# A change to a kernel

A Trainium2 kernel in raw Bass. Each change is traced through the code before it is run; then its result is given, and at the end why.

## The inputs

From the reference program:

~~~python
kernel_name = 'mk_decoder_preln_d1_seqx_r8_9f9217'
~~~

The reference program's inputs, by name, type and shape:

~~~text
x: float32 [128, 64, 128]
ctx_1024: float32 [128, 64, 128]
mask_Bx1xSxS2_bf0: bool [128, 1, 64, 64]
L0_attn_qkv_w: float32 [384, 128]
L0_attn_qkv_b: float32 [384]
L0_attn_out_w: float32 [128, 128]
L0_attn_out_b: float32 [128]
L0_xattn_wq_w: float32 [128, 128]
L0_xattn_wq_b: float32 [128]
L0_xattn_wk_w: float32 [128, 128]
L0_xattn_wk_b: float32 [128]
L0_xattn_wv_w: float32 [128, 128]
L0_xattn_wv_b: float32 [128]
L0_xattn_wo_w: float32 [128, 128]
L0_xattn_wo_b: float32 [128]
L0_xattn_ln_g: float32 [128]
L0_xattn_ln_b: float32 [128]
L0_ffn_centroids: float32 [8, 128]
L0_ffn_ln_g: float32 [8, 128]
L0_ffn_ln_b: float32 [8, 128]
L0_ffn_w1: float32 [8, 512, 128]
L0_ffn_b1: float32 [8, 512]
L0_ffn_w2: float32 [8, 128, 512]
L0_ffn_b2: float32 [8, 128]
~~~

## The kernel

This version passes the check below. Parts that the changes do not touch are left out, as marked.

~~~python
from contextlib import ExitStack
import numpy as np
import concourse.bass as bass
from concourse import mybir
FP32 = mybir.dt.float32
F32R = mybir.dt.float32r
BF16 = mybir.dt.bfloat16
I32 = mybir.dt.int32
U32 = mybir.dt.uint32
ALU = mybir.AluOpType
ACT = mybir.ActivationFunctionType
AX = mybir.AxisListType
P = 128
D = 128
H, HD = 16, 8
# ... lines 16 to 18 left out
E, F = 8, 512
FC = F // P
EPS = 1e-5
NEG = -1.0e30
RB = 8
# ... lines 24 to 32 left out
    def done(self, name):
        assert self.names[self.next] == name, (self.names[self.next], name)
        self.next = (self.next + 1) % len(self.names)
        return self.sem, 1
class Stage:
    def __init__(self, name, pieces, total, sem):
        self.piece = {}
        for p in pieces.split("|"):
            steps = Steps(sem(f"{name}_{p.split()[0]}"), p, total)
            self.piece.update({step: steps for step in p.split()})
    def done(self, name):
        return self.piece[name].done(name)
class Group:
    def __init__(self, c, it=None):
        self.c, self.it = c, it
        self.n = c if it is None else it * 2 + c
        self.half = c // 2 if it is None else it + c // 2
        self.par = c % 2
    def back(self, k):
        return Group(self.c - k, self.it)
    def within(self, total):
        return self.it is not None or 0 <= self.c < total
class Block:
    def __init__(self, c, it=None, step=0):
        self.c, self.it, self.step = c, it, step
        self.n = c if it is None else it * step + c
        self.half = c // 2 if it is None else it * (step // 2) + c // 2
        self.quarter = c // 4 if it is None else it * (step // 4) + c // 4
        self.turn = c // RB if it is None or step < RB else it * (step // RB) + c // RB
    def within(self, total):
        return self.it is not None or 0 <= self.c < total
    def on(self, k):
        return Block(self.c + k, self.it, self.step)
class Waits:
    passed = None
def wait_for(eng, sem, v, alone=False):
    if not isinstance(v, int):
        eng.wait_ge(sem, v)
        if alone or eng.engine in (mybir.EngineType.Pool, mybir.EngineType.SP):
# ... lines 72 to 74 left out
def wait(eng, steps, n, name, alone=False):
    if isinstance(steps, Stage):
        steps = steps.piece[name]
    wait_for(eng, steps.sem, steps.at(n, name), alone)
def wait_dma(eng, sems, g, count=1):
    wait_for(eng, sems[g.par], (g.half + 1) * (16 * count))
def decoder_kernel(nc, x, ctx, mask, wself, wcross, bcol, brow, cent, w1t, lngb, b1c, w2t, b2r,
# ... lines 82 to 84 left out
    NT = T // P
    NG = NT // J
    CAP = T + P
    NBLK = NT + E
# ... lines 89 to 94 left out
    with es:
        def sb(name, shape, dt=FP32):
            return es.enter_context(nc.sbuf_tensor(name, shape, dt))
        def two(name, shape, dt=FP32):
            return [sb(f"{name}_{i}", shape, dt) for i in range(2)]
# ... lines 100 to 108 left out
        cf = sb("cf", [P, 4 * SQ + D + P + 4 + 4 + E + NT + P + NBLK])
# ... lines 110 to 114 left out
        identf = cf[:, o:o + P]
# ... lines 116 to 124 left out
        blkno = cf[:, o:o + NBLK]
# ... lines 126 to 137 left out
        w1 = sb("w1", [P, E, F])
# ... lines 139 to 144 left out
        xin = two("xin", [P, J, D])
        xn = two("xn", [P, J, D])
        xT = sb("xT", [P, TG])
        t1 = two("t1_", [P, TG])
        t2 = two("t2_", [P, TG])
# ... lines 150 to 155 left out
        qst = two("qst", [P, 4, TG], F32R)
        qex = sb("qex", [P, 4, 4, TG], F32R)
        kst = two("kst", [P, 4, 2 * J, P], F32R)
        qz = two("qz", [P, 2 * J, P], F32R)
        kex = two("kex", [P, 4, TG], F32R)
        vau = two("vau", [P, J, H, 32])
        mx = sb("mx", [P, J, H])
        mt = sb("mt", [P, J, 4, 2, 4], BF16)
        prob = two("prob", [P, 512])
        ot = sb("ot", [P, J, 4, 2, 2, 16])
        rd = sb("rd", [P, J, 4, 2, 2])
        on = sb("on", [P, J, 2, 2, 4, HD])
        ont = two("ont", [P, J, 2, 2, 32])
        xr = two("xr", [P, J, D])
        cin = two("cin", [P, J, D])
        cxT = sb("cxT", [P, TG])
        x1 = two("x1", [P, J, D])
# ... lines 173 to 178 left out
        r2s = two("r2s", [P, J, 2, D])
        y1 = sb("y1", [P, J, D])
        yn = sb("yn", [P, J, D])
        pay = two("pay", [P, J, ROW])
        xp = sb("xp", [P, J, D])
        xpT = sb("xpT", [P, TG])
        stat = {s: sb(f"stat_{s}", [P, J, 6]) for s in "LTURQ"}
        mv = {s: sb(f"mv_{s}", [P, J, 2]) for s in "LTURQ"}
        ve = {s: sb(f"ve_{s}", [P, J]) for s in "LTURQ"}
        rs = {s: sb(f"rs_{s}", [P, J]) for s in "LTURQ"}
        nb = {s: sb(f"nb_{s}", [P, J]) for s in "LTU"}
        rc = sb("rc", [P, J])
        rm = sb("rm", [P, J])
        mx8 = sb("mx8", [P, J, 8])
        ix8 = sb("ix8", [P, J, 8], U32)
        idf = sb("idf", [P, J])
        ohb = sb("ohb", [P, J, E], BF16)
        ea = sb("ea", [P, J])
        ea1 = sb("ea1", [P, J])
        cnt = sb("cnt", [P, E])
        rk = sb("rk", [P, J, E])
        slf = sb("slf", [P, J])
        sli = two("sli", [P, J], I32)
        ti = sb("ti", [P, E], I32)
        nbf = sb("nbf", [P, E])
        cum = sb("cum", [P, E])
        geb = sb("geb", [P, NBLK, E])
        gnb = sb("gnb", [P, NBLK, E])
        bex = sb("bex", [P, NBLK])
        bst = sb("bst", [P, NBLK])
        btf = sb("btf", [P, 2, NBLK])
        bti = sb("bti", [P, 2, NBLK], I32)
        pri = sb("pri", [P, E], I32)
        padt = sb("padt", [P, ROW])
        rb = [sb(f"rb{i}", [P, ROW]) for i in range(RB)]
        idi = [sb(f"idi{i}", [P, 1], I32) for i in range(4)]
# ... lines 215 to 227 stand in the diff
        pe_s = stage_steps("pe_scores_for_max", "s0 | s1 | s2 | s3 | m0 m1")
        pe_a = stage_steps("pe_attention", "s0 | s1 | s2 | s3 | p0 | p1 | p2 | p3")
        pe_t = stage_steps("pe_cross", "cT | out | KV | xT | gram | Q2 | R | o2")
        pe_r = stage_steps("pe_route", "xT | aff | rank")
        ac_l = stage_steps("act_norm_x", "n")
        ac_f = stage_steps("act_front", "xT | V0 V1 | qhi | z0 z1 | khi | x0 x1 x2 x3")
        ac_s = stage_steps("act_maxima", "m0 m1 | e1 e2 e3")
        ac_a = stage_steps("act_exp", "e0 | e1 | e2 | e3")
        ac_t = stage_steps("act_cross", "cT | k0 k1 v | n | xT | Q2 | R | z")
        ac_r = stage_steps("act_route", "xT | id ea")
        dv_l = stage_steps("dve_norm_x", "b0 b1 a0 a1")
        dv_f = stage_steps("dve_front", "q1 q2 | k1 k2")
        dv_s = stage_steps("dve_maxima", "m0 | m1 | m2 | m3 | hi lo | e0")
        dv_a = stage_steps("dve_attention", "ot | rd n0 n1 n2 n3 tr")
        dv_t = stage_steps("dve_cross", "x1 b0 b1 a0 a1 | mt | y0 y1 c0 c1 d0 d1")
        dv_r = stage_steps("dve_route", "b0 b1 a0 a1 | c p0 p1 | d0 d1 e0 e1 | cm B | "
                           "g0 g1 i0 i1 idm o0 o1 | al1 al | rk tot pr sl si")
        po_l = stage_steps("pool_norm_x", "eps pow mr nb")
        po_f = stage_steps("pool_front", "qf | qlo | kf | klo")
        po_t = stage_steps("pool_cross", "xb | eps pow mr nb | xnb x1b | eps2 pow2 mr2 nb2 | zg | x2")
        po_r = stage_steps("pool_route", "eps pow | eps2 pow2 | A R C")
        d_x = [sem(f"dma_x{i}") for i in range(2)]
        d_xr = [sem(f"dma_x_again{i}") for i in range(2)]
        d_c = [sem(f"dma_ctx{i}") for i in range(2)]
        d_q = [sem(f"dma_q_stack{i}") for i in range(2)]
        d_k = [sem(f"dma_k_stack{i}") for i in range(2)]
        d_s = [sem(f"dma_scatter{i}") for i in range(2)]
        d_const = sem("dma_constants")
        d_late = sem("dma_late_constants")
        d_mask = sem("dma_mask")
        d_weights = sem("dma_ffn_weights")
        d_pad = sem("dma_pad_rows")
        s_vec = sem("setup_vector")
        s_pool = sem("setup_pool")
        s_pe = sem("setup_tensor")
        s_tab = sem("block_table")
        s_part = sem("setup_bias_parts")
        s_pads = sem("pad_rows_known")
        s_gain = sem("gain_in_weights")
        s_b1 = sem("offset_in_bias")
        s_zero = sem("setup_vector_zeros")
        s_pz = sem("setup_pool_zeros")
        s_mask = sem("setup_mask")
        s_chain = sem("block_table_chain")
# ... lines 272 to 278 stand in the diff
            wait(eng, ffn[kind], n, kind)
        def wait_rows(eng, b):
            wait_for(eng, d_rb[b.c % RB], (b.turn + 1) * 16)
        def wait_out(eng, b):
            wait_for(eng, d_o[b.c % 4], b.quarter * 16)
        block = es.enter_context(nc.Block())
        DEPTH = 5
        FIRST, TOTAL = DEPTH + 2, NG + DEPTH
        QUIET = 2
        LOOPS = (NG - 1 - FIRST) // 2
        def stage(g, back, op, *args):
            if g.back(back).within(NG):
                op(g.back(back), *args)
        def rounds(eng, one, before_last=None, early=None):
            for i in range(FIRST):
                one(Group(i))
                if early:
                    early(i)
            with eng.Fori(0, LOOPS) as it:
                one(Group(FIRST, it))
                one(Group(FIRST + 1, it))
            for i in range(FIRST + 2 * LOOPS, TOTAL + 1):
                if i >= NG + QUIET - 1 and before_last:
                    before_last(i - (NG + QUIET - 1))
                one(Group(i))
        BANK = {
            "x_turned": bank[0],
            "queries": bank[0],
            "values": bank[0],
            "max_scores0": bank[0],
            "max_scores3": bank[0],
            "max_rows0": bank[0],
            "through_output": bank[0],
            "keys": bank[1],
            "max_scores2": bank[1],
            "max_rows1": bank[1],
            "scores3": bank[1],
            "max_scores1": bank[2],
            "ctx_turned": bank[2],
            "values_keys": bank[2],
            "x1_turned": bank[2],
            "x2_turned": bank[2],
            "affinities": bank[2],
            "cross_keys_values": bank[3],
            "scores2": bank[3],
            "cross_queries": bank[3],
            "scores0": bank[4],
            "weighted": bank[4],
            "projected": bank[4],
            "scores1": bank[5],
            "cross_output": bank[6],
            "ranks": bank[6],
# ... lines 331 to 333 left out
        def _(sp):
# ... lines 335 to 339 left out
            def late_loads(i):
# ... lines 341 to 348 left out
                if i < 4:
                    part = slice(i * E // 4, (i + 1) * E // 4)
                    sp.dma_start(w1[:, part, :], w1t[:, part, :]).then_inc(d_weights, 16)
                    sp.dma_start(w2[:, part, :, :], w2t[:, part, :, :]).then_inc(d_weights, 16)
            def load_x(g):
                wait(sp, ac_l, g.n - 2, "n")
                sp.dma_start(xin[g.par][:, :, :],
                             x_rows[bass.ds(g.n * TG, TG), :].rearrange("(j p) d -> p j d", j=J)
                             ).then_inc(d_x[g.par], 16)
            def load_again(g):
                wait(sp, dv_t, g.n - 2, "x1")
                sp.dma_start(xr[g.par][:, :, :],
                             x_rows[bass.ds(g.n * TG, TG), :].rearrange("(j p) d -> p j d", j=J)
                             ).then_inc(d_xr[g.par], 16)
                wait(sp, pe_t, g.n - 2, "cT")
                sp.dma_start(cin[g.par][:, :, :],
                             c_rows[bass.ds(g.n * TG, TG), :].rearrange("(j p) d -> p j d", j=J)
                             ).then_inc(d_c[g.par], 16)
            def stack_q(g):
                if g.it is None and g.n == 0:
                    sp.wait_ge(s_vec, 1)
                    sp.wait_ge(s_pool, 1)
                wait(sp, dv_s, g.n - 2, "e0")
# ... lines 372 to 378 left out
            def stack_k(g):
                if g.it is None and g.n == 0:
# ... lines 381 to 398 left out
            for e in range(E // 2):
                at = nc.sync.value_load(pri[0:1, e:e + 1], min_val=0, max_val=(e + 1) * CAP - P)
                sp.dma_start(rows[bass.ds(at, P), :], padt[:, :]).then_inc(d_pad, 16)
# ... lines 402 to 405 left out
            def fetch(b):
                wait_b(sp, "pool_id", b.n - RB)
                wait_b(sp, "dve_yo", b.n - RB)
                at = nc.sync.value_load(bti[0:1, 1, bass.ds(b.n, 1)], min_val=0, max_val=E * CAP)
                sp.dma_start(rb[b.c % RB][:, :], rows[bass.ds(at, P), :]).then_inc(d_rb[b.c % RB], 16)
            for c in range(RB):
                fetch(Block(c))
            with nc.sync.Fori(1, NBLK // RB) as it:
                for u in range(RB):
                    fetch(Block(u, it, RB))
            for i in range(4):
                sp.wait_ge(d_o[i], 16 * NBLK // RB)
        @block.tensor
        def _(pe):
            mm, tr = nc.tensor.matmul, nc.tensor.transpose
            pe.wait_ge(d_const, 16 * N_CONST)
            pe.wait_ge(s_vec, 2)
            mm(M[0][:, 0:D], bvx[:, :], WO, start=True, stop=True).then_inc(s_pe, 1)
            BEFORE = {
# ... lines 425 to 454 left out
                "cross_keys_values": [(ac_t, "Q2", -2), (ac_a, "e2", -1), (ac_t, "v", -1)],
                "scores2": [(ac_t, "v", 0), (ac_t, "Q2", -2), (ac_a, "e2", -1)],
                "cross_queries": [(ac_a, "e2", 1), (ac_t, "v", 1), (ac_t, "Q2", -1)],
                "scores0": [(dv_t, "x1", -1), (dv_a, "ot", -1), (ac_a, "e0", -1)],
                "weighted": [(ac_a, "e0", 0), (dv_t, "x1", -1), (dv_a, "ot", -1)],
                "projected": [(dv_a, "ot", 0), (ac_a, "e0", 0), (dv_t, "x1", -1)],
                "scores1": [(ac_a, "e1", -1)],
# ... lines 462 to 464 left out
            def free(g, use):
                for stage, name, ahead in BEFORE[use] if g.it is None else BEFORE[use][:1]:
                    wait(pe, stage, g.n + ahead, name)
            def x_turned(g):
                wait(pe, ac_l, g.n, "n")
                free(g, "x_turned")
                for j in range(J):
                    last = tr(BANK["x_turned"][:, j * P:(j + 1) * P], xn[g.par][:, j, :], identf)
                last.then_inc(*pe_f.done("xT"))
            def queries(g):
                wait(pe, ac_f, g.n, "xT")
                free(g, "queries")
                for i, w in enumerate((WQ, WQR)):
                    last = mm(BANK["queries"][:, i * TG:(i + 1) * TG], w, xT[:, :], start=True, stop=True)
                last.then_inc(*pe_f.done("QQ"))
            def keys(g):
                wait(pe, ac_f, g.n, "xT")
                free(g, "keys")
                for i, w in enumerate((WK, WKR)):
                    last = mm(BANK["keys"][:, i * TG:(i + 1) * TG], w, xT[:, :], start=True, stop=True)
                last.then_inc(*pe_f.done("KK"))
            def values(g):
                wait(pe, ac_f, g.n, "xT")
                free(g, "values")
                for j in range(J):
                    last = mm(BANK["values"][:, j * D:(j + 1) * D], xT[:, j * P:(j + 1) * P], WV,
                              start=True, stop=True)
                last.then_inc(*pe_f.done("V"))
            def max_scores(g, k):
# ... lines 494 to 497 left out
                mm(bank_[:, :], ident_b[:, :], negq_b[:, :], start=True, stop=False)
                for j in range(J):
                    for b in range(2):
                        q = 2 * j + b
                        last = mm(bank_[:, 256 * j:256 * j + 256], qz[g.par][strip, q, :],
# ... lines 503 to 505 left out
            def max_rows(g):
                wait(pe, dv_s, g.n, "lo")
                for i in range(2):
                    free(g, f"max_rows{i}")
                    for h_ in range(2):
                        for j in range(J):
                            last = mm(BANK[f"max_rows{i}"][96:104, (2 * h_ + j) * P:(2 * h_ + j + 1) * P],
# ... lines 513 to 515 left out
            def scores(g, k):
                j, c = k // 2, k % 2
                if k == 0:
                    wait_dma(pe, d_k, g, 12)
                    wait(pe, dv_s, g.n, "e0")
# ... lines 521 to 523 left out
                mm(bank_[:, :], ident_b[:, :], negk_b[:, :], start=True, stop=False)
                for r_ in range(2):
                    for b in range(2):
                        q = 2 * j + b
                        last = mm(bank_[:, 256 * r_:256 * r_ + 256], kst[g.par][:, 2 * c + r_, q, :],
# ... lines 529 to 531 left out
            def weighted(g, k):
# ... lines 533 to 537 left out
                for i in range(8):
# ... lines 539 to 541 left out
                    last = mm(o_, vau[g.par][:, j, h, :], prob[k % 2][:, i * SQ:(i + 1) * SQ],
                              start=True, stop=True, tile_position=(0, 32 * (h // 4)))
                last.then_inc(*pe_a.done(f"p{k}"))
            def ctx_turned(g):
                wait_dma(pe, d_c, g)
                free(g, "ctx_turned")
                for j in range(J):
                    last = tr(BANK["ctx_turned"][:, j * P:(j + 1) * P], cin[g.par][:, j, :], identf)
                last.then_inc(*pe_t.done("cT"))
            def projected(g):
                wait(pe, dv_a, g.n, "tr")
                free(g, "projected")
                for j in range(J):
                    last = mm(BANK["projected"][:, j * D:(j + 1) * D],
# ... lines 556 to 558 left out
            def x1_turned(g):
                wait(pe, ac_t, g.n, "n")
                free(g, "x1_turned")
                for j in range(J):
                    last = tr(BANK["x1_turned"][:, j * P:(j + 1) * P], xn1[:, j, :], identf)
                last.then_inc(*pe_t.done("xT"))
            def cross_keys_values(g):
                wait(pe, ac_t, g.n, "cT")
                free(g, "cross_keys_values")
                for j in range(J):
                    o_ = BANK["cross_keys_values"][:, j * 256:(j + 1) * 256]
                    mm(o_, ones_b[:, :], bkv[:, :], start=True, stop=False)
                    last = mm(o_, cxT[:, j * P:(j + 1) * P], wc[:, 1:3, :], start=False, stop=True)
                last.then_inc(*pe_t.done("KV"))
            def cross_queries(g):
                wait(pe, ac_t, g.n, "xT")
                free(g, "cross_queries")
                mm(BANK["cross_queries"][:, 0:TG], wc[:, 0, :], xT1[:, :], start=True, stop=True
                   ).then_inc(*pe_t.done("Q2"))
            def values_keys(g):
                wait(pe, ac_t, g.n, "v")
                free(g, "values_keys")
                for j in range(J):
                    last = mm(BANK["values_keys"][:, j * 256:(j + 1) * 256], v2[:, j, :], k2[:, j, :, :],
                              start=True, stop=True)
                last.then_inc(*pe_t.done("gram"))
            def through_output(g):
                wait(pe, dv_t, g.n, "mt")
                free(g, "through_output")
                for j in range(J):
                    for b in range(2):
                        last = mm(BANK["through_output"][:, (2 * j + b) * D:(2 * j + b + 1) * D],
                                  mt2[:, j, b, :], wc[:, 3, :], start=True, stop=True)
                last.then_inc(*pe_t.done("R"))
            def cross_output(g):
# ... lines 594 to 596 left out
                for j in range(J):
                    last = mm(BANK["cross_output"][:, j * 256:(j + 1) * 256], q2[:, j * P:(j + 1) * P],
                              r2s[g.par][:, j, :, :], start=True, stop=True)
                last.then_inc(*pe_t.done("o2"))
            def x2_turned(g):
                wait(pe, dv_r, g.n, "p1")
                free(g, "x2_turned")
                for j in range(J):
                    last = tr(BANK["x2_turned"][:, j * P:(j + 1) * P], xp[:, j, :], identf)
                last.then_inc(*pe_r.done("xT"))
            def affinities(g):
                wait(pe, ac_r, g.n, "xT")
                free(g, "affinities")
                for j in range(J):
                    last = mm(BANK["affinities"][:, j * E:(j + 1) * E], xpT[:, j * P:(j + 1) * P], cT[:, :],
                              start=True, stop=True)
                last.then_inc(*pe_r.done("aff"))
            def ranks(g):
# ... lines 615 to 617 left out
                for j in range(J + 1):
                    for i in range(min(j + 1, J)):
                        last = mm(bank_[:, j * E:(j + 1) * E], tri_b[:, :] if i == j else ones_b[:, :],
                                  ohb[:, i, :], start=i == 0, stop=i == min(j, J - 1))
                last.then_inc(*pe_r.done("rank"))
            def expert_offsets(part):
# ... lines 624 to 630 left out
                for e in range(part * count, min(E, (part + 1) * count)):
                    for c in range(FC):
                        last = mm(BANK["scores1"][:, e * FC + c:e * FC + c + 1],
                                  w1[:, e, c * P:(c + 1) * P], gb[:, 1, e:e + 1], start=True, stop=True)
# ... lines 635 to 639 left out
                stage(g, 2, weighted, 3)
                stage(g, 3, cross_queries)
                stage(g, 1, max_rows)
                stage(g, 1, ctx_turned)
                stage(g, 3, cross_output)
                stage(g, 0, x_turned)
                stage(g, 4, x2_turned)
                stage(g, 0, queries)
                stage(g, 0, keys)
                stage(g, 2, projected)
                stage(g, 0, values)
                stage(g, 1, cross_keys_values)
                stage(g, 4, affinities)
                stage(g, 1, scores, 0)
                stage(g, 1, scores, 1)
                stage(g, 0, max_scores, 0)
                stage(g, 4, ranks)
                stage(g, 0, max_scores, 1)
                stage(g, 0, max_scores, 2)
                stage(g, 1, scores, 2)
                stage(g, 0, max_scores, 3)
                stage(g, 1, weighted, 0)
                stage(g, 1, values_keys)
                stage(g, 1, weighted, 1)
                stage(g, 1, scores, 3)
                stage(g, 2, x1_turned)
            rounds(nc.tensor, one, expert_offsets)
            wait(pe, dv_r, NG - 1, "tot")
            def expert(b):
                return nc.tensor.value_load(bti[0:1, 0, bass.ds(b.n, 1)], min_val=0, max_val=E - 1)
            def transposed(b):
# ... lines 671 to 691 stand in the diff
                wait_b(pe, "dve_relu", b.n)
                wait_b(pe, "dve_yb", b.n - 1)
                for c in range(FC):
                    last = mm(M[1][:, 0:D], hT[u][:, c, :], w2[:, bass.ds(e, 1), c, :],
                              start=c == 0, stop=c == FC - 1)
                last.then_inc(*ffn["pe_y"].done("pe_y"))
# ... lines 698 to 716 stand in the diff
            transposed(Block(1))
# ... lines 718 to 724 stand in the diff
            def norm_x(g):
                wait(ac, po_l, g.n, "nb")
                wait(ac, pe_f, g.n - 2, "xT")
                for j in range(J):
                    last = act(xn[g.par][:, j, :], xin[g.par][:, j, :], ACT.Identity,
                               bias=nb["L"][:, j:j + 1], scale=rs["L"][:, j:j + 1])
                last.then_inc(*ac_l.done("n"))
            def x_turned(g):
                wait(ac, pe_f, g.n, "xT")
                wait(ac, pe_f, g.n - 1, "QQ")
                wait(ac, pe_f, g.n - 1, "KK")
                wait(ac, pe_f, g.n - 1, "V")
                cp(xT[:, :], BANK["x_turned"][:, 0:TG]).then_inc(*ac_f.done("xT"))
            def values(g):
                wait(ac, pe_f, g.n, "V")
                wait(ac, pe_a, g.n - 2, "p3")
                for b in range(2):
                    cp(vau[g.par][64 * b:64 * b + 64, :, :, 16 * b:16 * b + HD],
                       BANK["values"][64 * b:64 * b + 64, 0:TG].rearrange("p (j h d) -> p j h d", j=J, h=H)
                       ).then_inc(*ac_f.done(f"V{b}"))
            def q_high(g):
                wait(ac, po_f, g.n, "qf")
                wait_dma(ac, d_q, g.back(1), 12)
                cp(qhi[:, :], qf[:, :]).then_inc(*ac_f.done("qhi"))
            def q_padded(g):
                wait(ac, po_f, g.n, "qf")
                wait(ac, pe_s, g.n - 2, "s3")
                qd = qz[g.par][:, :, :].rearrange("p (j b) (c q) -> p j b c q", b=2, c=2)
                qs_ = qf[:, :].rearrange("p (j b q) -> p j b q", j=J, b=2)
                for b in range(2):
                    cp(qd[:, :, b, b, :], qs_[:, :, b, :]).then_inc(*ac_f.done(f"z{b}"))
            def k_high(g):
# ... lines 757 to 759 left out
                for b in range(2):
                    last = cp(diag[:, :, b, b, :],
# ... lines 762 to 769 left out
            def max_rows(g):
                wait_dma(ac, d_q, g, 12)
                wait(ac, ac_s, g.n - 2, "e3")
                wait(ac, dv_s, g.n - 2, "e0")
                for i in range(2):
                    wait(ac, pe_s, g.n, f"m{i}")
                    cp(qst[g.par][96:104, 2 * i:2 * i + 2, :].rearrange("p r t -> p (r t)"),
# ... lines 777 to 790 left out
            def ctx_turned(g):
                wait(ac, pe_t, g.n, "cT")
                wait(ac, pe_t, g.n - 1, "KV")
                cp(cxT[:, :], BANK["ctx_turned"][:, 0:TG]).then_inc(*ac_t.done("cT"))
            def cross_keys_values(g):
# ... lines 796 to 798 left out
                for b in range(2):
                    rows_ = slice(64 * b, 64 * b + 64)
                    cp(k2[rows_, :, b, :], kv[rows_, :, 0, :]).then_inc(*ac_t.done(f"k{b}"))
                cp(v2[:, :, :], kv[:, :, 1, :]).then_inc(*ac_t.done("v"))
# ... lines 803 to 810 left out
            def x1_turned(g):
                wait(ac, pe_t, g.n, "xT")
                wait(ac, pe_t, g.n - 1, "Q2")
                cp(xT1[:, :], BANK["x1_turned"][:, 0:TG]).then_inc(*ac_t.done("xT"))
# ... lines 815 to 819 left out
            def through_output(g):
                wait(ac, pe_t, g.n, "R")
                wait(ac, pe_t, g.n - 2, "o2")
                cp(r2s[g.par][:, :, :, :].rearrange("p j b d -> p (j b d)"), BANK["through_output"][:, :]
# ... lines 824 to 831 left out
            def x2_turned(g):
                wait(ac, pe_r, g.n, "xT")
                wait(ac, pe_r, g.n - 1, "aff")
                cp(xpT[:, :], BANK["x2_turned"][:, 0:TG]).then_inc(*ac_r.done("xT"))
            def exp_affinity(g):
                wait(ac, po_t, g.n, "x2")
                cp(pay[g.par][:, :, C_ID], tokid[:, bass.ds(g.n * J, J)]).then_inc(*ac_r.done("id"))
# ... lines 839 to 851 left out
                stage(g, 4, x2_turned)
                stage(g, 0, q_high)
                stage(g, 0, q_padded)
                stage(g, 0, values)
                stage(g, 0, k_by_head)
                stage(g, 0, k_high)
                stage(g, 1, cross_keys_values)
                stage(g, 1, exp, 0)
                stage(g, 1, exp, 1)
                stage(g, 2, norm_x1)
                stage(g, 3, norm_y)
                stage(g, 4, exp_affinity)
                stage(g, 1, exp, 2)
            ac.wait_ge(d_const, 16 * N_CONST)
            ac.wait_ge(s_vec, 1)
            ac.wait_ge(s_pool, 1)
            rounds(nc.scalar, one)
            ac.wait_ge(d_late, 16 * N_LATE)
            ac.wait_ge(s_pe, 2)
            for e in range(E):
                last = act(w1[:, e, :], w1[:, e, :], ACT.Copy, scale=gb[:, 0, e:e + 1])
            last.then_inc(s_gain, 1)
            ac.wait_ge(s_pads, 1)
            for e in range(E // 2, E):
                at = nc.scalar.value_load(pri[0:1, e:e + 1], min_val=0, max_val=(e + 1) * CAP - P)
                ac.dma_start(rows[bass.ds(at, P), :], padt[:, :]).then_inc(d_pad, 16)
            ac.wait_ge(s_tab, 1)
            ac.wait_ge(s_b1, 1)
            def turned(b):
                wait_b(ac, "pe_xT", b.n)
                wait_b(ac, "pe_h", b.n - 2)
# ... lines 883 to 889 stand in the diff
                               bias=b1[:, bass.ds(e, 1), c])
# ... lines 891 to 910 stand in the diff
            def stats(stage, n, src, key, b, a):
                for j in range(J):
                    v.bn_stats(stat[key][:, j, :], src(j)).then_inc(*stage.done(f"{b}{j}"))
                wait(dv, stage, n, f"{b}1", alone=True)
                for j in range(J):
                    v.bn_aggr(mv[key][:, j, :], stat[key][:, j, :]).then_inc(*stage.done(f"{a}{j}"))
            def stats_x(g):
                wait(dv, po_l, g.n - 1, "nb")
                wait(dv, dv_l, g.n - 1, "a1")
                wait_dma(dv, d_x, g)
                stats(dv_l, g.n, lambda j: xin[g.par][:, j, :], "L", "b", "a")
            def rotate_q(g):
                wait(dv, pe_f, g.n, "QQ")
                wait(dv, po_f, g.n - 1, "qf")
                for i, buf in enumerate((t1, t2)):
                    v.scalar_tensor_tensor(
                        buf[0][:, :].rearrange("p (s t) -> p s t", t=SQ),
                        BANK["queries"][:, i * TG:(i + 1) * TG].rearrange("p (s t) -> p s t", t=SQ),
                        bc[:, i:i + 1], rope[i].unsqueeze(1).broadcast_to((P, 2 * J, SQ)), ALU.add, ALU.mult
                    ).then_inc(*dv_f.done(f"q{i + 1}"))
            def rotate_k(g):
                wait(dv, pe_f, g.n, "KK")
                wait(dv, po_f, g.n - 1, "kf")
                for i, buf in enumerate((t1, t2)):
                    v.scalar_tensor_tensor(
                        buf[1][:, :].rearrange("p (s t) -> p s t", t=SQ),
                        BANK["keys"][:, i * TG:(i + 1) * TG].rearrange("p (s t) -> p s t", t=SQ),
                        bc[:, 2 + i:3 + i], rope[2 + i].unsqueeze(1).broadcast_to((P, 2 * J, SQ)),
                        ALU.add, ALU.mult).then_inc(*dv_f.done(f"k{i + 1}"))
            def row_max(g, k):
# ... lines 941 to 955 left out
            def q_by_head(g):
                wait(dv, ac_s, g.n, "m1")
                wait(dv, pe_a, g.n - 1, "s3")
                v.tensor_scalar(qex[:, :, 0, :], qst[g.par][:, :, :].bitcast(FP32),
                                own4s[:, 0:1], None, ALU.mult).then_inc(*dv_s.done("e0"))
# ... lines 961 to 965 left out
            def divide(g):
# ... lines 967 to 969 left out
                wait(dv, dv_a, g.n - 1, "tr")
                for j in range(J):
                    for b in range(2):
                        v.tensor_tensor(
                            on[:, j, b, :, :, :], ot[:, j, :, :, b, 0:HD].rearrange("p g q d -> p q g d"),
# ... lines 975 to 978 left out
                v.transpose(ont[g.par][:, :, :, :, :].rearrange("p j b q t -> p (j b q t)"),
                            on[:, :, :, :, :, :].rearrange("p j b q g d -> p (j b q g d)")
                            ).then_inc(*dv_a.done("tr"))
# ... lines 982 to 1018 left out
                v.scalar_tensor_tensor(rc[:, :], mv["R"][:, :, 0], -1.0, rs["R"][:, :],
                                       ALU.mult, ALU.mult).then_inc(*dv_r.done("c"))
# ... lines 1021 to 1023 left out
                    v.tensor_scalar(xp[:, j, :], pay[g.par][:, j, 0:D], rs["R"][:, j:j + 1], rc[:, j:j + 1],
                                    ALU.mult, ALU.add).then_inc(*dv_r.done(f"p{j}"))
# ... lines 1026 to 1037 left out
            def choose(g):
                aff = BANK["affinities"][:, 0:J * E].rearrange("p (j e) -> p j e", j=J)
                wait(dv, pe_r, g.n, "aff")
                wait(dv, ac_r, g.n - 1, "ea", alone=True)
                for j in range(J):
                    v.max(mx8[:, j, :], aff[:, j, :]).then_inc(*dv_r.done(f"g{j}"))
                wait(dv, dv_r, g.n, "g1", alone=True)
# ... lines 1045 to 1117 left out
            v.tensor_copy(ident_b[:, :], identf)
# ... lines 1119 to 1129 left out
            v.tensor_scalar(bkv[:, :], part[0][:, :], identf[:, 0:1], None, ALU.mult).then_inc(s_part, 1)
            for i in range(1, 3):
                dv.wait_ge(s_part, 4 + i)
                v.scalar_tensor_tensor(bkv[:, :], part[i][:, :], identf[:, i:i + 1], bkv[:, :],
# ... lines 1134 to 1136 left out
            v.tensor_tensor(BO, M[0][:, 0:D], BO, ALU.add).then_inc(s_vec, 1)
# ... lines 1138 to 1150 left out
            cs = [0]
            def link(ins):
                cs[0] += 1
                ins.then_inc(s_chain, 1)
                dv.wait_ge(s_chain, cs[0])
            wait(dv, dv_r, NG - 1, "tot")
            v.tensor_copy(pri[:, :], cnt[:, :]).then_inc(s_pads, 1)
            link(v.scalar_tensor_tensor(nbf[:, :], iota8, -float(CAP), cnt[:, :], ALU.mult, ALU.add))
            link(v.tensor_scalar(nbf[:, :], nbf[:, :], float(P - 1), None, ALU.add))
            link(v.tensor_copy(ti[:, :], nbf[:, :]))
            link(v.tensor_scalar(ti[:, :], ti[:, :], 7, None, ALU.logical_shift_right))
            link(v.tensor_copy(nbf[:, :], ti[:, :]))
            link(v.tensor_copy(cum[:, :], nbf[:, :]))
            for e in range(1, E):
                link(v.tensor_tensor(cum[:, e:e + 1], cum[:, e - 1:e], cum[:, e:e + 1], ALU.add))
            link(v.tensor_tensor(geb[:, :, :], blkno.unsqueeze(2).broadcast_to((P, NBLK, E)),
                                 cum[:, :].unsqueeze(1).broadcast_to((P, NBLK, E)), ALU.is_ge))
            link(v.tensor_tensor(gnb[:, :, :], geb[:, :, :],
                                 nbf[:, :].unsqueeze(1).broadcast_to((P, NBLK, E)), ALU.mult))
            link(v.tensor_reduce(bex[:, :], geb[:, :, :], AX.X, ALU.add))
            link(v.tensor_reduce(bst[:, :], gnb[:, :, :], AX.X, ALU.add))
            link(v.tensor_tensor(bst[:, :], blkno, bst[:, :], ALU.subtract))
            link(v.tensor_scalar(bst[:, :], bst[:, :], float(P), None, ALU.mult))
            link(v.scalar_tensor_tensor(bst[:, :], bex[:, :], float(CAP), bst[:, :], ALU.mult, ALU.add))
            link(v.tensor_scalar(btf[:, 1, :], bst[:, :], float(E * CAP), None, ALU.min))
            link(v.tensor_scalar(btf[:, 0, :], bex[:, :], float(E - 1), None, ALU.min))
            v.tensor_copy(bti[:, :, :], btf[:, :, :]).then_inc(s_tab, 1)
            def rows_in(b):
                q = b.c % RB
                wait_rows(dv, b)
                wait_b(dv, "pe_xT", b.n - 2)
# ... lines 1182 to 1195 stand in the diff
                                           b1[:, bass.ds(e, 1), c], 0.0, ALU.add, ALU.max)
                last.then_inc(*ffn["dve_relu"].done("dve_relu"))
            def finish(b, e):
                u, q = b.c % 2, b.c % RB
                wait_b(dv, "pe_y", b.n)
                v.tensor_tensor(yb[u][:, :], M[1][:, 0:D], b2[:, bass.ds(e, 1), :], ALU.add
                                ).then_inc(*ffn["dve_yb"].done("dve_yb"))
                wait_b(dv, "dve_yb", b.n)
                wait_b(dv, "pool_base", b.n)
                wait_out(dv, b)
                v.scalar_tensor_tensor(yo[b.c % 4][:, :], yb[u][:, :], rb[q][:, C_AL:C_AL + 1], bs[q][:, :],
                                       ALU.mult, ALU.add).then_inc(*ffn["dve_yo"].done("dve_yo"))
# ... lines 1208 to 1227 stand in the diff
                            b1[:, :, :].rearrange("p e c -> p (e c)"), ALU.add).then_inc(s_b1, 1)
            dv.wait_ge(s_b1, 1)
            for c in range(3):
                rows_in(Block(c))
# ... lines 1232 to 1238 stand in the diff
            def inv_std(stage, n, key, tail=""):
                v.tensor_scalar(ve[key][:, :], mv[key][:, :, 1], EPS, None, ALU.add
                                ).then_inc(*stage.done("eps" + tail))
                wait(po, stage, n, "eps" + tail)
                v.tensor_tensor(rs[key][:, :], ve[key][:, :], half[:, :], ALU.pow
                                ).then_inc(*stage.done("pow" + tail))
            def offset(stage, n, key, tail=""):
                wait(po, stage, n, "pow" + tail)
                v.tensor_tensor(nb[key][:, :], mv[key][:, :, 0], rs[key][:, :], ALU.mult
                                ).then_inc(*stage.done("mr" + tail))
                wait(po, stage, n, "mr" + tail)
                v.tensor_scalar(nb[key][:, :], nb[key][:, :], -1.0, None, ALU.mult
                                ).then_inc(*stage.done("nb" + tail))
            def std_x(g):
                wait(po, dv_l, g.n, "a1")
                wait(po, ac_l, g.n - 1, "n")
                inv_std(po_l, g.n, "L")
                offset(po_l, g.n, "L")
            def q_sum(g):
                wait(po, dv_f, g.n, "q2")
                wait(po, po_f, g.n - 1, "qlo")
                wait(po, ac_f, g.n - 1, "z1")
                wait(po, ac_f, g.n - 1, "qhi")
                v.tensor_tensor(qf[:, :], t1[0][:, :], t2[0][:, :], ALU.add).then_inc(*po_f.done("qf"))
            def q_low(g):
                wait(po, ac_f, g.n, "qhi")
                wait_dma(po, d_q, g.back(1), 12)
                v.tensor_tensor(qlo[:, :], qf[:, :], qhi[:, :].bitcast(FP32), ALU.subtract
                                ).then_inc(*po_f.done("qlo"))
            def k_sum(g):
                wait(po, dv_f, g.n, "k2")
# ... lines 1270 to 1319 left out
            def std_norm(g):
                wait(po, dv_r, g.n, "e1")
# ... lines 1322 to 1324 left out
            def row_scalars(g):
                px = pay[g.par]
                if g.it is None and g.n == 0:
# ... lines 1328 to 1331 left out
                v.tensor_tensor(px[:, :, C_A], rs["R"][:, :], rs["Q"][:, :], ALU.mult
                                ).then_inc(*po_r.done("A"))
                v.tensor_scalar(px[:, :, C_R], rs["R"][:, :], 1.0, None, ALU.add
                                ).then_inc(*po_r.done("R"))
                v.tensor_tensor(px[:, :, C_C], rc[:, :], pen[:, bass.ds(g.n * J, J)], ALU.add
                                ).then_inc(*po_r.done("C"))
            def scatter_rows(g):
# ... lines 1339 to 1343 left out
                for j in range(J):
                    v.indirect_dma_start(
                        out=rows, out_offset=bass.IndirectOffsetOnAxis(ap=sli[g.par][:, j:j + 1], axis=0),
# ... lines 1347 to 1378 left out
            def step(b):
                u, q = b.c % 2, b.c % RB
                wait_rows(po, b)
                wait_b(po, "dve_yo", b.n - RB)
                v.tensor_scalar(bs[q][:, :], rb[q][:, 0:D], rb[q][:, C_R:C_R + 1], rb[q][:, C_C:C_C + 1],
                                ALU.mult, ALU.add).then_inc(*ffn["pool_base"].done("pool_base"))
                wait_out(po, b)
                v.tensor_copy(idi[b.c % 4][:, :], rb[q][:, C_ID:C_ID + 1]).then_inc(*ffn["pool_id"].done("pool_id"))
            def scatter(b):
# ... lines 1388 to 1390 left out
                v.indirect_dma_start(
                    out=o_rows, out_offset=bass.IndirectOffsetOnAxis(ap=idi[b.c % 4][:, 0:1], axis=0),
                    in_=yo[b.c % 4][:, :], in_offset=None, bounds_check=T - 1, oob_is_err=False
                ).then_inc(d_o[b.c % 4], 16)
            step(Block(0))
            for c in range(RB):
                step(Block(c + 1))
                scatter(Block(c))
            with nc.gpsimd.Fori(1, NBLK // RB - 1) as it:
                for u in range(RB):
                    step(Block(u + 1, it, RB))
                    scatter(Block(u, it, RB))
            for c in range(NBLK - RB, NBLK):
                if c + 1 < NBLK:
                    step(Block(c + 1))
                scatter(Block(c))
# ... lines 1407 to 1468 left out
~~~

## The check

Each version is built for the chip and then run in the instruction-level simulator with its race detector on. The run must end, and the outputs must be finite and agree with the reference within bounds. A version can fail by a data race, a semaphore race, a deadlock, NaN or inf, wrong values, a read of memory that it has not written, or a refusal by the build. The simulator fills memory that was never written with NaN and refuses most reads of bytes that still belong to an earlier tile.

## Change 1, to the kernel above

~~~diff
--- before.py
+++ after.py
@@ -215,13 +215,13 @@
         xh = two("xh", [P, D])
         bs = [sb(f"bs{i}", [P, D]) for i in range(RB)]
         xhT = two("xhT", [P, P])
-        hs = two("hs", [P, F])
+        w1b = two("w1b", [P, F])
         hT = two("hT", [P, FC, P])
         yb = two("yb", [P, D])
         yo = [sb(f"yo{i}", [P, D]) for i in range(4)]
         bank = [es.enter_context(nc.psum_tensor(f"bank{i}", [P, 512], FP32)) for i in range(8)]
-        M, B1 = bank[0:3], bank[3:5]
-        HT = [[M[2], bank[5]], [bank[6], bank[7]]]
+        M = bank[0:2]
+        HT = [bank[2:4], bank[6:8]]
         def stage_steps(name, pieces):
             return Stage(name, pieces, NG, sem)
         pe_f = stage_steps("pe_front", "xT | QQ | KK | V")
@@ -272,7 +272,7 @@
         d_rb = [sem(f"dma_rows{i}") for i in range(RB)]
         d_o = [sem(f"dma_out{i}") for i in range(4)]
         ffn = {k: Steps(sem(f"ffn_{k}"), k, NBLK) for k in
-               ("pe_xT", "pe_h", "pe_hT", "pe_y", "act_xT", "act_relu", "dve_xh", "dve_h", "dve_relu",
+               ("pe_xT", "pe_h", "pe_y", "act_xT", "act_w1", "act_relu", "dve_xh", "dve_relu",
                 "dve_yb", "dve_yo", "pool_base", "pool_id")}
         Waits.passed = sem("waits_passed")
         def wait_b(eng, kind, n):
@@ -671,21 +671,16 @@
                 wait_b(pe, "dve_xh", b.n)
                 wait_b(pe, "act_xT", b.n - 1)
                 tr(M[0][:, 0:P], xh[b.c % 2][:, :], identf).then_inc(*ffn["pe_xT"].done("pe_xT"))
-            def hidden(b, e):
+            def hidden(b):
                 u = b.c % 2
                 wait_b(pe, "act_xT", b.n)
-                wait_b(pe, "dve_h", b.n - 2)
-                mm(B1[u][:, :], xhT[u][:, :], w1[:, bass.ds(e, 1), :], start=True, stop=True
-                   ).then_inc(*ffn["pe_h"].done("pe_h"))
-            def turned(b):
-                u = b.c % 2
-                wait_b(pe, "dve_h", b.n)
+                wait_b(pe, "act_w1", b.n)
                 wait_b(pe, "act_relu", b.n - 2)
                 wait_b(pe, "dve_relu", b.n - 2)
                 for c in range(FC):
-                    last = tr(HT[u][c // 2][:, (c % 2) * P:(c % 2 + 1) * P], hs[u][:, c * P:(c + 1) * P],
-                              identf)
-                last.then_inc(*ffn["pe_hT"].done("pe_hT"))
+                    last = mm(HT[u][c // 2][:, (c % 2) * P:(c % 2 + 1) * P], w1b[u][:, c * P:(c + 1) * P],
+                              xhT[u][:, :], start=True, stop=True)
+                last.then_inc(*ffn["pe_h"].done("pe_h"))
             def second(b, e):
                 u = b.c % 2
                 wait_b(pe, "act_relu", b.n)
@@ -698,19 +693,15 @@
             pe.wait_ge(s_gain, 1)
             pe.wait_ge(s_tab, 1)
             def steps(blocks):
-                e = expert(blocks[0])
                 for b in blocks:
                     if b.within(NBLK):
-                        hidden(b, e)
+                        hidden(b)
                     if b is blocks[0]:
-                        e2, e1 = (expert(b.on(k)) if b.on(k).within(NBLK) else None for k in (-2, -1))
+                        e1 = expert(b.on(-1)) if b.on(-1).within(NBLK) else None
                     if b.on(-1).within(NBLK):
-                        turned(b.on(-1))
-                    if b.on(-2).within(NBLK):
-                        second(b.on(-2), e2)
-                    e2, e1, e = e1, e, None
-                    if b is not blocks[-1] and b.on(1).within(NBLK):
-                        e = expert(b.on(1))
+                        second(b.on(-1), e1)
+                    if b is not blocks[-1] and b.within(NBLK):
+                        e1 = expert(b)
                     if b.on(2).within(NBLK):
                         transposed(b.on(2))
             transposed(Block(0))
@@ -718,7 +709,7 @@
             steps([Block(c) for c in range(RB)])
             with nc.tensor.Fori(1, NBLK // RB - 1) as it:
                 steps([Block(u, it, RB) for u in range(RB)])
-            steps([Block(c) for c in range(NBLK - RB, NBLK + 2)])
+            steps([Block(c) for c in range(NBLK - RB, NBLK + 1)])
         @block.scalar
         def _(ac):
             act, cp = nc.scalar.activation, nc.scalar.copy
@@ -883,7 +874,7 @@
                 cp(xhT[b.c % 2][:, :], M[0][:, 0:P]).then_inc(*ffn["act_xT"].done("act_xT"))
             def relu(b, e):
                 u = b.c % 2
-                wait_b(ac, "pe_hT", b.n)
+                wait_b(ac, "pe_h", b.n)
                 wait_b(ac, "pe_y", b.n - 2)
                 for c in range(2):
                     last = act(hT[u][:, c, :], HT[u][0][:, c * P:(c + 1) * P], ACT.Relu,
@@ -891,20 +882,30 @@
                 last.then_inc(*ffn["act_relu"].done("act_relu"))
             def expert(b):
                 return nc.scalar.value_load(bti[0:1, 0, bass.ds(b.n, 1)], min_val=0, max_val=E - 1)
+            def stage_w1(b, e):
+                u = b.c % 2
+                wait_b(ac, "pe_h", b.n - 2)
+                cp(w1b[u][:, :], w1[:, bass.ds(e, 1), :].rearrange("p e f -> p (e f)")
+                   ).then_inc(*ffn["act_w1"].done("act_w1"))
             def steps(blocks):
-                e = expert(blocks[0].on(-1)) if blocks[0].on(-1).within(NBLK) else None
+                e0, e1 = expert(blocks[0]), expert(blocks[0].on(1))
+                if blocks[0].it is None and blocks[0].n == 0:
+                    stage_w1(blocks[0], e0)
+                    stage_w1(blocks[0].on(1), e1)
                 for b in blocks:
-                    if b.on(-1).within(NBLK):
-                        relu(b.on(-1), e)
-                    e = expert(b) if b is not blocks[-1] and b.within(NBLK) else None
+                    e2 = expert(b.on(2)) if b.on(2).within(NBLK) else None
+                    relu(b, e0)
                     if b.on(2).within(NBLK):
+                        stage_w1(b.on(2), e2)
                         turned(b.on(2))
+                    e0, e1 = e1, e2
+            ac.wait_ge(s_gain, 1)
             turned(Block(0))
             turned(Block(1))
             steps([Block(c) for c in range(RB)])
             with nc.scalar.Fori(1, NBLK // RB - 1) as it:
                 steps([Block(u, it, RB) for u in range(RB)])
-            steps([Block(c) for c in range(NBLK - RB, NBLK + 1)])
+            steps([Block(c) for c in range(NBLK - RB, NBLK)])
         @block.vector
         def _(dv):
             v = nc.vector
@@ -1182,14 +1183,9 @@
                 v.tensor_scalar(xh[b.c % 2][:, :], rb[q][:, 0:D], rb[q][:, C_A:C_A + 1],
                                 rb[q][:, C_B:C_B + 1], ALU.mult, ALU.add
                                 ).then_inc(*ffn["dve_xh"].done("dve_xh"))
-            def hidden(b):
+            def relu(b, e):
                 u = b.c % 2
                 wait_b(dv, "pe_h", b.n)
-                wait_b(dv, "pe_hT", b.n - 2)
-                v.tensor_copy(hs[u][:, :], B1[u][:, :]).then_inc(*ffn["dve_h"].done("dve_h"))
-            def relu(b, e):
-                u = b.c % 2
-                wait_b(dv, "pe_hT", b.n)
                 wait_b(dv, "pe_y", b.n - 2)
                 for c in range(2, FC):
                     last = v.tensor_scalar(hT[u][:, c, :], HT[u][1][:, (c - 2) * P:(c - 1) * P],
@@ -1208,20 +1204,20 @@
             def expert(b):
                 return nc.vector.value_load(bti[0:1, 0, bass.ds(b.n, 1)], min_val=0, max_val=E - 1)
             def steps(blocks):
+                e1 = e0 = None
                 for b in blocks:
-                    if b.within(NBLK):
-                        hidden(b)
                     if b.on(3).within(NBLK):
                         rows_in(b.on(3))
                     if b is blocks[0]:
-                        e2, e1 = (expert(b.on(k)) if b.on(k).within(NBLK) else None for k in (-2, -1))
+                        e1 = expert(b.on(-1)) if b.on(-1).within(NBLK) else None
+                        e0 = expert(b)
+                    if b.within(NBLK):
+                        relu(b, e0)
                     if b.on(-1).within(NBLK):
-                        relu(b.on(-1), e1)
-                    if b.on(-2).within(NBLK):
-                        finish(b.on(-2), e2)
-                    e2, e1 = e1, None
-                    if b is not blocks[-1] and b.within(NBLK):
-                        e1 = expert(b)
+                        finish(b.on(-1), e1)
+                    e1, e0 = e0, None
+                    if b is not blocks[-1] and b.on(1).within(NBLK):
+                        e0 = expert(b.on(1))
             dv.wait_ge(d_late, 16 * N_LATE)
             dv.wait_ge(s_pe, 2)
             v.tensor_tensor(b1[:, :, :].rearrange("p e c -> p (e c)"), BANK["scores1"][:, 0:E * FC],
@@ -1232,7 +1228,7 @@
             steps([Block(c) for c in range(RB)])
             with nc.vector.Fori(1, NBLK // RB - 1) as it:
                 steps([Block(u, it, RB) for u in range(RB)])
-            steps([Block(c) for c in range(NBLK - RB, NBLK + 2)])
+            steps([Block(c) for c in range(NBLK - RB, NBLK + 1)])
         @block.gpsimd
         def _(po):
             v = nc.gpsimd
~~~

### Trace

**Step 1. Hunks in order.**
- Buffers: `hs` becomes `w1b`, a pair of `[P, F]` FP32. `M` shrinks to banks 0-1, `B1` goes, and `HT` becomes banks 2,3 and 6,7.
- `ffn`: `pe_hT` and `dve_h` go, `act_w1` comes.
- PE `hidden`: four matmuls from `w1b` and `xhT` straight into `HT`. The PE transposes of `hs` go.
- PE `steps`: `second` lags by one block instead of two, and the tail ends at `NBLK`.
- ACT: `relu` waits on `pe_h`. New `stage_w1`, no lag in `steps`, new `s_gain` wait, tail range shortened.
- DVE: `hidden` goes, `relu` waits on `pe_h`, `finish` lags by one, tail ends at `NBLK`.

**Step 2. Space, names, semaphores.** The pair `w1b` takes the bytes `hs` took, so SBUF is unchanged. Semaphores drop by one. No printed line still names `hs`, `B1`, `pe_hT`, `dve_h` or `M[2]`. Printed uses of `M` are `M[0]` and `M[1]`. Some setup lines are left out and are not guessed at.

**Step 3. Is the new product the same one?** Old: `mm(B1, xhT, w1[e])` gave [token, f], and a transpose then gave [f, token]. New: stationary `w1b[u][:, c*P:(c+1)*P]` is [d, 128 f], moving `xhT[u]` is [d, 128 tokens]. The Trainium skill's TensorE page gives a matmul as `lhsT.T @ rhs`, so the output is [f, token] with f on partitions, which is what `relu` reads with bias `b1[:, ds(e,1), c]`. Chunks 0,1 land in `HT[u][0]` columns 0-255 and chunks 2,3 in `HT[u][1]`, matching the ACT range `range(2)` and the DVE range `range(2, FC)` with `(c - 2) * P`. The values agree.

**Step 4. Does the second `start=True` in a bank harm the first chunk?** The PSUM page says the flag clears bits over the bank and not data. Each chunk is one complete matmul with `stop=True`; nothing accumulates onto it later. No loss.

**Step 5. Is `w1` final before `stage_w1` reads it?** ACT scales `w1[:, e, :]` for all e, and the last instruction raises `s_gain`. The new `ac.wait_ge(s_gain, 1)` stands before `steps`, after those scalings, and the ACT queue is FIFO. PE also waits for value 1, with a single increment, so no ambiguity. `expert` reads `bti` after `ac.wait_ge(s_tab, 1)`. The operand `w1[:, ds(e,1), :]` merged to `[P, 512]` is SBUF to SBUF with a register offset; dynamic operands already feed ACT as `b1[:, bass.ds(e, 1), c]`.

**Step 6. `w1b` slots by hand.** ACT stages blocks 0 and 1 at the start into slots 0 and 1. At b=0: `relu(0)`, then `stage_w1(2)` into slot 0, waiting for `pe_h` of 0, whose last matmul has read slot 0. At b=7: stage 9. The loop's first trip (it=1) has block 8; the first-time guard `blocks[0].it is None and blocks[0].n == 0` is false, and 10 is staged next. In the tail, block `NBLK - RB` has n nonzero, so no restaging; `b.on(2).within(NBLK)` stops at `NBLK - 1`. Every block is staged once, in order. PE waits `act_w1` for b.n, so reads follow writes, and the increment rides on the copy.

**Step 7. Expert values.** ACT: e0, e1 loaded for the first two blocks, e2 for b+2, then shifted; `relu(b, e0)` gets b's expert at each trip. PE: at blocks[0] e1 is `expert(b-1)`, afterwards `expert(b)` is kept for the next `second`; at b=0 it is None and `second` is skipped because `Block(-1)` is not within. In the loop `on(-1)` has c=-1, n=8·it−1 and u=1, which is odd as it should be. DVE: e0 is b's and e1 b−1's; at block `NBLK` `relu` is skipped and `finish(NBLK-1, e1)` holds the right value. All three shift correctly.

**Step 8. Other reuse.** `xhT[u]`: `turned(b+2)` waits `pe_h` of b, which is now the last of four matmuls reading it. `hT[u]`: both relus wait `pe_y` of b−2. `HT[u]`: PE waits `act_relu` and `dve_relu` of b−2, each on the last read. `M[1]`: `second` waits `dve_yb` of b−1. `M[0]`: `transposed` waits `act_xT` of b−1. The removed waits on `dve_h` and `pe_hT` guarded only `hs`, `B1` and the old bank hand-over, all gone.

**Step 9. Bank collisions.** ACT reads bank 2 or 6 and DVE bank 3 or 7 of a block, while PE writes the other pair. Banks 0 and 1 are apart. `HT` shares none of these with another live use. Entry from the routing phase: banks 2, 3 and 6 last held affinities, cross work and ranks. PE waits `dv_r` "tot", and `hidden(0)` also follows `act_xT` 0 and, via the transpose, `dve_xh` 0, both behind all earlier ACT and DVE work on FIFO queues. The bank 5 read for `s_b1` no longer meets `HT`. Closed.

**Step 10. Can the shorter pipeline lock?** First trips: DVE does `rows_in` 0-2; the third waits `pe_xT` 0. PE transposes 0; ACT turns 0; PE transposes 1; ACT turns 1 and stages 0, 1. PE `hidden(0)` needs those only, then `transposed(2)` needs `dve_xh` 2 and `act_xT` 1. DVE b=0: `rows_in(3)` waits `pe_xT` 1, met; `relu(0)` follows `pe_h` 0. ACT `relu(0)`, stage 2, then `turned(2)` awaits `pe_xT` 2.
Middle b: PE `hidden(b)` needs relus of b−2; `second(b-1)` needs relus of b−1, which need `pe_h` of b−1 and `pe_y` of b−3, all earlier. DVE `rows_in(b+3)` needs `pe_xT` of b+1, issued in PE's step b−1 after `second(b-2)`, which needs `dve_yb` of b−3: done. `finish(b-1)` needs `pe_y` of b−1, which needs nothing later from DVE. Its `wait_out` needs the scatter of b−5, and Pool's `step` runs ahead by one block only. No cycle.
Tail: PE and DVE at `NBLK` run only `second` and `finish`; ACT has nothing left. Counts balance.

**Step 11. Registers and waits.** ACT now holds up to three expert values; the old PE code already held e, e1 and e2. The body of the dynamic-wait helper is partly left out, but `stage_w1` uses the same `wait_b` on ACT as `turned` does.

**Step 12. Weighing.** Riskiest new access: the ACT copy overwriting `w1b[u]` while PE might still read block b−2. It closes on `wait_b(ac, "pe_h", b.n - 2)` with the increment on the last matmul. A small doubt remains over unprinted uses of `M[2]` and the builder's view of the merged dynamic slice. The forecast is that the version will pass.

Verdict before the run: it passes the check (chance of passing: 87 in 100).

### Result

The version passed the check. It also gave the right result on a Trainium2 chip.

## Why change 1 passed

A near version failed with a data race:

~~~text
RaceCondition: Single-core race (core 0)
WRITE(w1b_0) without proper synchronization with prior op READ(w1b_0) which is PE instruction #3816, but this WRITE is only synchronized with PE instructions through #3815.
Prior Instruction I-3878 :  PE Matmult wait:S[ffn_dve_relu]>=R[PE_tmp_3874] out=[dt.float32@bank2_set:[[512, 128], [1, 128]]] in=[dt.float32@xhT_0_set:[[128, 128], [1, 128]], dt.float32@w1b_0_set:[[512, 128], [1, 128]]] start_tensor_calc=True stop_tensor_calc=True tile_size=(128, 128) tile_position=(0, 0) 
[cut]
~~~

From that version to this one:

~~~diff
--- before.py
+++ after.py
@@ -885,13 +885,10 @@
             def stage_w1(b, e):
                 u = b.c % 2
-                wait(ac, ffn["pe_h"], b.n - 2, "pe_h", alone=True)
+                wait_b(ac, "pe_h", b.n - 2)
                 cp(w1b[u][:, :], w1[:, bass.ds(e, 1), :].rearrange("p e f -> p (e f)")
                    ).then_inc(*ffn["act_w1"].done("act_w1"))
             def steps(blocks):
-                e0 = e1 = None
-                if blocks[0].c >= 1:
-                    e0, e1 = expert(blocks[0]), expert(blocks[0].on(1))
-                else:
-                    e0, e1 = expert(blocks[0]), expert(blocks[0].on(1))
+                e0, e1 = expert(blocks[0]), expert(blocks[0].on(1))
+                if blocks[0].it is None and blocks[0].n == 0:
                     stage_w1(blocks[0], e0)
                     stage_w1(blocks[0].on(1), e1)
~~~

The weakest place is the prologue in ACT's `steps`. The loop over `w1b` already stages block b+2 in trip b, so blocks 8 and 9 are copied while 6 and 7 are handled. A second staging at the head of each group would copy them again. What keeps it right is `if blocks[0].it is None and blocks[0].n == 0:`, which holds only for the first group.

The near version chose by `blocks[0].c >= 1`. Inside `Fori` the group starts with `Block(0, it, RB)`, whose `c` is 0 on every trip, so its `else` staged again. For block 8 that copy waits only for `pe_h` of 6, while the earlier copy for 8 has already let PE's `hidden(8)` start reading `w1b_0`. The message fits: an unordered WRITE of `w1b_0` against a PE matmul that reads `xhT_0` and `w1b_0` into `bank2`, synchronized one PE instruction short. The likely pair is the repeated copy and the first matmul of an even block's `hidden`; the message names neither block nor writer. Each extra copy also raises `act_w1`, so later waits pass early.

The rule comes from the code: one staging per block, its slot freed by `pe_h` of b−2. The `wait` to `wait_b` edit lies in the same hunk; its separate effect was not run.

The trace in hindsight. Step 6 decided it: it walked block 8 through the first loop trip, found the guard false, and counted each block staged once, in order. Steps 8 and 10 supplied the remaining slot and cycle checks. Step 2 rested on left-out setup lines and step 11 on a helper partly left out. The pass settles the doubts in step 12: no unprinted use of `M[2]` broke the build, and the merged dynamic slice was accepted; the chip run, reported separately, also gave the right result.

To carry over. When a software pipeline gains a prologue inside a function shared by the unrolled head, the dynamic loop and the tail, evaluate its guard for each caller: a per-group index such as `c` can be 0 on every loop trip, so count how often each block is staged.
